# A change to a kernel

A Trainium2 kernel in raw Bass. Each change is traced through the code before it is run; then its result is given, and at the end why.

## The inputs

The reference program's inputs, by name, type and shape:

~~~text
x: float32 [2, 2048, 512]
ctx_768: float32 [2, 128, 384]
g_xattn: float32 [2]
g_ffn: float32 [2]
L0_xattn_Wq: float32 [512, 512]
L0_xattn_bq: float32 [512]
L0_xattn_Wkv: float32 [1024, 384]
L0_xattn_bkv: float32 [1024]
L0_xattn_Wo: float32 [512, 512]
L0_xattn_bo: float32 [512]
L0_ffn_w_router: float32 [512]
L0_ffn_W_qkv: float32 [1536, 512]
L0_ffn_W_out: float32 [512, 512]
L0_ffn_g1: float32 [512]
L0_ffn_g2: float32 [512]
L0_ffn_W1: float32 [1365, 512]
L0_ffn_W2: float32 [1365, 512]
L0_ffn_W3: float32 [512, 1365]
L1_xattn_Wq: float32 [512, 1024]
L1_xattn_Wk: float32 [384, 1024]
L1_xattn_Wv: float32 [384, 1024]
L1_xattn_Wo: float32 [1024, 512]
L1_xattn_bo: float32 [512]
L1_ffn_w1: float32 [2048, 512]
L1_ffn_conv_w: float32 [2048, 1, 3]
L1_ffn_conv_b: float32 [2048]
L1_ffn_w2: float32 [512, 2048]
~~~

## The kernel

This version passes the check below. Parts that the changes do not touch are left out, as marked.

~~~python
from contextlib import ExitStack, contextmanager
import numpy as np
import concourse.bass as bass
from concourse import mybir
ALU = mybir.AluOpType
# ... lines 6 to 11 stand in the diff
P = 128
NB = 2
S = 2048
D = 512
KD = D // P
CTX = 128
DC = 384
KC = DC // P
H = 16
TILE = 512
SUB = TILE // P
LAPS = S // TILE
STEPS = NB * LAPS
HG = 4
GROUPS = H // HG
CAP = 256
HALVES = CAP // P
# ... lines 29 to 39 left out
def stage_semaphores(nc, prefix):
    handles = []
    def sem(name):
        handles.append(nc.alloc_semaphore(name=prefix + name))
        return handles[-1]
    yield sem
    nc.clear_and_free_semaphores(handles)
    nc.all_engine_barrier()
def need(eng, sem, value):
    if not (isinstance(value, int) and value <= 0):
        eng.wait_ge(sem, value)
# ... lines 51 to 66 left out
def is_last(lap, par, n):
    return isinstance(lap, int) and 2 * lap + par >= STEPS - n
def tile_view(x):
    return x.rearrange("(b n c p) d -> b n p c d", b=NB, c=SUB, p=P)
def constants(nc, ctx, io):
    c = {}
    def sb(name, shape, dt):
        c[name] = ctx.enter_context(nc.sbuf_tensor(name, shape, dt))
# ... lines 75 to 80 stand in the diff
    tanhs = ctx.enter_context(nc.semaphore("gates_tanh"))
    with nc.Block() as block:
        @block.sync
        def _(sp):
            for n, name in enumerate(("g_xattn", "g_ffn")):
                sp.dma_start(graw[:, 2 * n:2 * n + 2],
                             io[name].rearrange("(a n) -> a n", a=1).to_broadcast([P, 2])).then_inc(loaded, 16)
        @block.gpsimd
        def _(pool):
            pool.memset(ident[:, :], 0.0).then_inc(made, 1)
            pool.memset(identb[:, :], 0.0).then_inc(made, 1)
# ... lines 92 to 115 stand in the diff
            @block.sync
            def _(sp):
                rows = lambda x: x.rearrange("(k p) n -> p k n", p=P)
                sp.dma_start(cT[:, :, :], rows(io["ctxT"])).then_inc(loaded, 16)
                sp.dma_start(wk[:, :, :], rows(io[L["wk"]])).then_inc(loaded, 16)
                sp.dma_start(wv[:, :, :], rows(io[L["wv"]])).then_inc(loaded, 16)
                if L["bias"]:
                    sp.dma_start(bk[:, :], io["bk0"]).then_inc(loaded, 16)
                    sp.dma_start(bv[:, :], io["bv0"].rearrange("(a n) -> a n", a=1).to_broadcast([P, inner]))\
                      .then_inc(loaded, 16)
            @block.tensor
            def _(pe):
                pe.wait_ge(loaded, 16 * n_loads)
                for n, (kind, a, h) in enumerate(jobs):
                    need(pe, kept, n - 3)
                    for k in range(KC):
                        if kind == "k":
                            mm = pe.matmul(ps[n % 4][:, 0:NB * CTX], wk[:, k, a * P:(a + 1) * P], cT[:, k, :],
                                           start=k == 0, stop=k == KC - 1)
                        else:
                            mm = pe.matmul(ps[n % 4][:, :], cT[:, k, a * CTX:(a + 1) * CTX],
                                           wv[:, k, h * TILE:(h + 1) * TILE], start=k == 0, stop=k == KC - 1)
                    mm.then_inc(made, 1)
            @block.vector
            def _(dve):
                for n, (kind, a, h) in enumerate(jobs):
                    dve.wait_ge(made, n + 1)
                    if kind == "k":
                        out, src = kT[:, a, :, :], ps[n % 4][:, 0:NB * CTX].rearrange("p (b c) -> p b c", b=NB)
                        if L["bias"]:
                            dve.tensor_scalar(out, src, bk[:, a:a + 1], None, ALU.add).then_inc(kept, 1)
                        else:
                            dve.tensor_copy(out, src).then_inc(kept, 1)
                    else:
                        out = V[:, a, h * TILE:(h + 1) * TILE]
                        if L["bias"]:
                            dve.tensor_tensor(out, ps[n % 4][:, :], bv[:, h * TILE:(h + 1) * TILE], ALU.add)\
# ... lines 153 to 158 stand in the diff
    QG = QT // GROUPS
    HT = P // dh
    name = L["name"]
    scale = float(dh) ** -0.5
# ... lines 163 to 184 stand in the diff
            N2 = [sb(f"xn2_{i}", [P, SUB, D]) for i in range(2)]
            rt = [sb(f"router{i}", [P, SUB]) for i in range(2)]
            junk = sb("junk", [P, D])
            tgf = cst["gates"][:, 2:3]
        else:
            N2 = [sb(f"xq_{i}", [P, SUB, D], BF16) for i in range(2)]
            N8 = sb("xq8", [P, SUB, D], I8)
            xn = sb("xn2", [P, SUB, D])
            am = sb("amax", [P, SUB])
            ra = sb("ramax", [P, SUB])
            rt = [sb(f"rs{i}", [P, SUB]) for i in range(2)]
            zb, zf, zeroed, edges = sb("zero_row", [1, D], BF16), sb("zero", [1, 1]), sem("zeroed"), sem("edges")
        st2, mv2 = sb("stats2", [P, SUB, BN]), sb("mv2", [P, SUB, 2])
        var2, rstd2 = sb("var2", [P, SUB]), sb("rstd2", [P, SUB])
        SC = ctx.enter_context(nc.psum_tensor(name + "SC", [P, HG, TILE], F32))
        PJ = ctx.enter_context(nc.psum_tensor(name + "PJ", [P, TILE], F32))
# ... lines 201 to 207 stand in the diff
        stored = [sem(f"stored{i}") for i in range(2)]
# ... lines 209 to 226 stand in the diff
            rows = lambda x: x.rearrange("(k p) n -> p k n", p=P)
            def load_x(lap, par):
                sp.dma_start(X[par][:, :, :], x_dr[par, lap]).then_inc(x_in[par], 16)
            for par in range(2):
                sp.sem_inc(stored[par], 48)
            load_x(0, 0)
            sp.dma_start(wq[:, :, :], rows(io[L["wq"]])).then_inc(w_in, 16)
            if L["bias"]:
                sp.dma_start(bq[:, :], io["bq0"]).then_inc(w_in, 16)
            load_x(0, 1)
            sp.dma_start(wo[:, :, :], rows(io[L["wo"]])).then_inc(b_in, 16)
            sp.dma_start(bo[:, :], io[L["bo"]].rearrange("(a n) -> a n", a=1).to_broadcast([P, D])).then_inc(b_in, 16)
            if post == "route":
                sp.dma_start(wr[:, :], io["w_router"].rearrange("(a n) -> a n", a=1).to_broadcast([P, D]))\
                  .then_inc(b_in, 16)
            if post == "quantise":
# ... lines 243 to 247 left out
                sp.wait_ge(edges, 16 * 4 * NB)
# ... lines 249 to 262 left out
            def step(lap, par):
                n = 2 * lap + par
                if not is_last(lap, par, 3):
# ... lines 266 to 268 left out
                sp.dma_start(R[par][:, :, :], x_dr[par, lap]).then_inc(r_in[par], 16)
                if not (isinstance(lap, int) and n == 0):
                    store(lap - 1 + par, par ^ 1)
            run_steps(sp, step, 2)
            store(LAPS - 1, 1)
            for par in range(2):
# ... lines 275 to 281 stand in the diff
            pool.wait_ge(b_in, 48 if post == "route" else 32)
            pool.tensor_scalar(bo[:, :], bo[:, :], tg, None, ALU.mult).then_inc(bo_ok, 1)
            def ln_rstd(n):
                pool.wait_ge(ln_var, n + 1)
                pool.tensor_tensor(rstd[:, :], var[:, :], cst["minus_half"][:, :], ALU.pow).then_inc(ln_rs, 1)
            def post_rstd(n, c):
                pool.wait_ge(p_var, SUB * n + c + 1)
                pool.tensor_tensor(rstd2[:, c:c + 1], var2[:, c:c + 1], cst["minus_half"][:, 0:1], ALU.pow)\
# ... lines 290 to 293 left out
            def step(lap, par):
# ... lines 295 to 298 left out
                for c in range(SUB):
                    if not first:
                        post_rstd(n - 1, c)
                    if c < 2:
                        if c == 0:
                            pool.wait_ge(r_in[par], 16 * (lap + 1))
                        for i in (2 * c, 2 * c + 1):
                            pool.tensor_tensor(R[par][:, i, :], R[par][:, i, :], bo[:, :], ALU.add)\
# ... lines 307 to 311 left out
        def _(act):
            act.wait_ge(b_in, 48 if post == "route" else 32)
            for k in range(QT):
                act.activation(wo[:, k, :], wo[:, k, :], ACT.Copy, scale=tg).then_inc(wo_ok, 1)
            def keep_xT(n, par, c):
                act.wait_ge(x_tr, SUB * n + c + 1)
                act.activation(xT[par][:, :, c * P:(c + 1) * P], TX[:, :, :], ACT.Copy).then_inc(x_te, 1)
# ... lines 319 to 327 stand in the diff
                keep_q(0, m)
            for c in range(SUB):
                keep_xT(1, 1, c)
            def step(lap, par):
                n = 2 * lap + par
                for j in range(GROUPS):
                    if j >= 2 and not is_last(lap, par, 2):
                        keep_xT(n + 2, par, 2 * (j - 2))
                    for g in range(HG):
                        act.wait_ge(s_mm, H * n + HG * j + g + 1)
                        act.activation(pr[:, g, :], SC[:, g, :], ACT.Exp, scale=scale).then_inc(s_ex, 1)
                    if not is_last(lap, par, 1):
                        for t in range(QG):
                            keep_q(n + 1, QG * j + t)
# ... lines 342 to 345 left out
        def _(pe):
# ... lines 347 to 353 left out
            def project_q(n, par, m):
                pe.wait_ge(x_te, SUB * (n + 1))
                need(pe, q_ev, QT * n + m)
                for k in range(KD):
                    mm = pe.matmul(PJ[:, :], wq[:, k, m * P:(m + 1) * P], xT[par][:, k, :],
                                   start=k == 0, stop=k == KD - 1)
                mm.then_inc(q_mm, 1)
            def project_out(n, par, c):
                pe.wait_ge(o_ok, QT * (n + 1))
                for k in range(QT):
                    mm = pe.matmul(PJ[:, :], oT[par][:, k, c * P:(c + 1) * P], wo[:, k, :],
                                   start=k == 0, stop=k == QT - 1)
# ... lines 366 to 368 left out
            pe.wait_ge(w_in, 32 if L["bias"] else 16)
            for m in range(QT):
                project_q(0, 0, m)
            for c in range(SUB):
                transpose_x(1, 1, c)
            def step(lap, par):
                n = 2 * lap + par
                first = isinstance(lap, int) and n == 0
                last = is_last(lap, par, 1)
                for j in range(GROUPS):
# ... lines 379 to 388 stand in the diff
                            pe.wait_ge(wo_ok, QT)
                        if not last or j == 0:
                            pe.wait_ge(q_ev, QT * (n + 1) + QG * j)
# ... lines 392 to 429 stand in the diff
                project_out(STEPS - 1, 1, c)
        @block.vector
        def _(dve):
            def ln_stats(n, lap, par):
                dve.wait_ge(x_in[par], 16 * (lap + 1))
# ... lines 435 to 440 left out
                dve.tensor_scalar(var[:, :], mv[:, :, 1], LN_EPS, None, ALU.add).then_inc(ln_var, 1)
            def ln_apply(n, par):
                dve.wait_ge(ln_rs, n + 1)
                for c in range(SUB):
                    dve.tensor_scalar(X[par][:, c, :], X[par][:, c, :], mv[:, c, 0:1], rstd[:, c:c + 1],
                                      ALU.subtract, ALU.mult).then_inc(ln_x, 1)
            def add_out(n, lap, par, c):
                dve.wait_ge(w_mm, SUB * n + c + 1)
                dve.wait_ge(biased, SUB * n + c + 1)
                dve.tensor_tensor(R[par][:, c, :], PJ[:, :], R[par][:, c, :], ALU.add).then_inc(fin, 1)
# ... lines 451 to 455 left out
                dve.tensor_scalar(var2[:, c:c + 1], mv2[:, c, 1:2], LN_EPS, None, ALU.add).then_inc(p_var, 1)
            def route(n, lap, par, c):
# ... lines 458 to 461 left out
                dve.tensor_scalar(N2[par][:, c, :], R[par][:, c, :], mv2[:, c, 0:1], rstd2[:, c:c + 1],
                                  ALU.subtract, ALU.mult).then_inc(p_xn, 1)
# ... lines 464 to 466 left out
                dve.scalar_tensor_tensor(out=R[par][:, c, :], in0=N2[par][:, c, :], scalar=tgf, in1=R[par][:, c, :],
                                         op0=ALU.mult, op1=ALU.add).then_inc(p_done, 1)
            def quantise(n, lap, par, c):
# ... lines 470 to 473 left out
                dve.tensor_scalar(xn[:, c, :], R[par][:, c, :], mv2[:, c, 0:1], rstd2[:, c:c + 1],
                                  ALU.subtract, ALU.mult).then_inc(p_xn, 1)
# ... lines 476 to 480 left out
                   .then_inc(p_ra, 1)
                dve.wait_ge(p_ra, 2 * k - 1)
                dve.reciprocal(ra[:, c:c + 1], rt[par][:, c:c + 1]).then_inc(p_ra, 1)
                dve.wait_ge(p_ra, 2 * k)
                dve.tensor_scalar(N8[:, c, :], xn[:, c, :], ra[:, c:c + 1], None, ALU.mult).then_inc(p_i8, 1)
# ... lines 486 to 496 stand in the diff
                ahead = not is_last(lap, par, 2)
# ... lines 498 to 529 stand in the diff
            run_steps(dve, step, 2)
            for c in range(SUB):
                add_out(STEPS - 1, LAPS - 1, 1, c)
                finish(STEPS - 1, LAPS - 1, 1, c)
LAYER0 = dict(name="A_", dh=32, inner=512, bias=True, gate=0, wk="WkT0", wv="WvT0", wq="WqT0", wo="WoT0", bo="bo0",
              x="x", out="x1_d", post="route")
LAYER1 = dict(name="D_", dh=64, inner=1024, bias=False, gate=1, wk="Wk1", wv="Wv1", wq="Wq1", wo="Wo1", bo="bo1",
              x="x1_d", out="x3_d", post="quantise")
def layout(a):
    a = {k: np.asarray(v) for k, v in a.items()}
    c = np.ascontiguousarray
    kv = a["L0_xattn_Wkv"].reshape(H, 2, 32, DC)
    bkv = a["L0_xattn_bkv"].reshape(H, 2, 32)
    return {
        "x": c(a["x"].reshape(NB * S, D)), "ctxT": c(a["ctx_768"].reshape(NB * CTX, DC).T),
        "g_xattn": a["g_xattn"], "g_ffn": a["g_ffn"],
        "WqT0": c(a["L0_xattn_Wq"].T), "bq0": c(a["L0_xattn_bq"].reshape(KD, P).T), "WoT0": c(a["L0_xattn_Wo"].T), "bo0": a["L0_xattn_bo"],
        "WkT0": c(kv[:, 0].reshape(D, DC).T), "WvT0": c(kv[:, 1].reshape(D, DC).T),
        "bk0": c(bkv[:, 0].reshape(KD, P).T), "bv0": c(bkv[:, 1].reshape(D)),
# ... lines 549 to 555 stand in the diff
    }
def choose_tokens(nc, io, cst, idx, xs, base, prefetch):
    NC = S // P
    with stage_semaphores(nc, "B_") as sem, ExitStack() as ctx:
        sb = lambda n, s, d=F32: ctx.enter_context(nc.sbuf_tensor("B_" + n, s, d))
        s_row, s_rc = sb("s_row", [P, NB, S]), sb("s_rc", [NB * NC, P])
        s_col, parts, rank = sb("s_col", [P, NB * NC]), sb("parts", [P, NB * NC, 3]), sb("rank", [P, NB * NC])
        junk, junk2 = sb("junk", [P, S], BF16), sb("junk2", [P, P], BF16)
        before, places = sb("before", [P, P]), sb("places", [P, CAP])
        tokf, tok = sb("tokf", [P, NB * NC, 2]), sb("tok", [P, NB * NC, 2], BF16)
        hot = sb("hot", [P, NC, CAP], BF16)
        idf, idg = sb("idf", [P, NB * HALVES, 2]), sb("idg", [P, NB * HALVES])
        tps = ctx.enter_context(nc.psum_tensor("B_tps", [P, NB * NC], F32))
        ips = ctx.enter_context(nc.psum_tensor("B_ips", [P, NB * HALVES, 2], F32))
        loaded, rows, turned, cols = sem("consts"), sem("rows"), sem("turned"), sem("cols")
        zeroed, counted, ranked, hots = sem("zeroed"), sem("counted"), sem("ranked"), sem("hots")
        found, conv, ready, got = sem("found"), sem("conv"), sem("idx_ready"), sem("gathered")
        with nc.Block() as block:
            @block.sync
            def _(sp):
                sp.dma_start(s_rc[:, :], io["scores_d"].rearrange("(c p) -> c p", p=P)).then_inc(rows, 16)
                for b in range(NB):
                    sp.dma_start(s_row[:, b, :], io["scores_d"][b * S:(b + 1) * S].rearrange("(a n) -> a n", a=1)
                                 .to_broadcast([P, S])).then_inc(rows, 16)
                sp.dma_start(before[:, :], io["c_before"]).then_inc(loaded, 16)
                sp.dma_start(places[:, :], io["c_places"].to_broadcast([P, CAP])).then_inc(loaded, 16)
                sp.dma_start(tokf[:, :, :], io["c_tok"]).then_inc(loaded, 16)
                prefetch(sp)
            @block.tensor
            def _(pe):
                pe.wait_ge(rows, 16 * (1 + NB))
                pe.transpose(tps[:, :], s_rc[:, :], cst["ident"][0:NB * NC, 0:NB * NC]).then_inc(turned, 1)
                for b in range(NB):
                    pe.wait_ge(hots, NC * (b + 1))
                    for h in range(HALVES):
                        for c in range(NC):
                            mm = pe.matmul(ips[:, b * HALVES + h, :], hot[:, c, h * P:(h + 1) * P],
                                           tok[:, b * NC + c, :], start=c == 0, stop=c == NC - 1)
                    mm.then_inc(found, 1)
            @block.vector
            def _(dve):
                dve.memset(parts[:, :, :], 0.0).then_inc(zeroed, 1)
                dve.wait_ge(turned, 1)
                dve.tensor_copy(s_col[:, :], tps[:, :]).then_inc(cols, 1)
                dve.wait_ge(loaded, 48)
# ... lines 601 to 603 left out
                for b in range(NB):
                    for c in range(NC):
# ... lines 606 to 613 left out
                        dve.scalar_tensor_tensor(out=junk2[:, :], in0=s_row[:, b, c * P:(c + 1) * P], scalar=own,
                                                 in1=before[:, :], op0=ALU.is_equal, op1=ALU.mult,
                                                 accum_out=parts[:, n, 2:3]).then_inc(counted, 1)
# ... lines 617 to 625 left out
                dve.wait_ge(found, NB)
                dve.tensor_copy(idf[:, :, :], ips[:, :, :]).then_inc(conv, 1)
                dve.wait_ge(conv, 1)
                dve.scalar_tensor_tensor(out=idg[:, :], in0=idf[:, :, 0], scalar=float(P), in1=idf[:, :, 1],
                                         op0=ALU.mult, op1=ALU.add).then_inc(conv, 1)
# ... lines 631 to 633 left out
            def _(pool):
                pool.wait_ge(ready, 1)
                for n in range(NB * HALVES):
                    for out, src in ((xs, "xn2_d"), (base, "x1_d")):
                        pool.indirect_dma_start(out[:, n, :], None, io[src], bass.IndirectOffsetOnAxis(
                            ap=idx[:, n:n + 1], axis=0)).then_inc(got, 16)
                pool.wait_ge(got, 16 * 2 * NB * HALVES)
def choice_layer(nc, io, cst):
    NS = NB * HALVES
    HD = D // H
    QT = D // P
    scale = float(HD) ** -0.5
    tgf = cst["gates"][:, 2:3]
    with stage_semaphores(nc, "C_") as sem, ExitStack() as ctx:
        sb = lambda n, s, d=F32: ctx.enter_context(nc.sbuf_tensor("C_" + n, s, d))
        idx = sb("idx", [P, NS], mybir.dt.uint32)
        xs, base = sb("xs", [P, NS, D]), sb("base", [P, NS, D])
# ... lines 651 to 655 left out
        def prefetch(sp):
            rows = lambda x: x.rearrange("(k p) n -> p k n", p=P)
            for n, g in enumerate(("g1", "g2")):
                sp.dma_start(gf[:, n, :], io[g].rearrange("(a n) -> a n", a=1).to_broadcast([P, D])).then_inc(w_in, 16)
            sp.dma_start(maskf[:, :, :], io["c_masks"]).then_inc(w_in, 16)
            sp.dma_start(wqkv[:, :, :], rows(io["WqkvT"])).then_inc(w_in, 16)
            sp.dma_start(wout[:, :, :], rows(io["WoutT"])).then_inc(w_in, 16)
            sp.dma_start(w1[:, :, :], rows(io["W1T"])).then_inc(w_in, 16)
            sp.dma_start(w2[:, :, :], rows(io["W2T"])).then_inc(w_in, 16)
# ... lines 665 to 668 left out
        qT, kT, V = wide[:, 0:QT, :], wide[:, QT:2 * QT, :], wide[:, 2 * QT:3 * QT, :]
        gT = wide
        ss, rs = sb("ss", [P, NS]), sb("rs", [P, NS])
        PS = ctx.enter_context(nc.psum_tensor("C_PS", [P, 8, TILE], F32))
        w3_in = sem("w3_in")
        def norm_dve(dve, x, g, tag, stat, ve, sc, out):
# ... lines 675 to 678 left out
            dve.tensor_scalar(ss[:, :], ss[:, :], 1.0 / D, RMS_EPS, ALU.mult, ALU.add).then_inc(ve, 1)
# ... lines 680 to 683 left out
        def norm_pool(pool, ve, sc):
            pool.wait_ge(ve, 1)
            pool.tensor_tensor(rs[:, :], ss[:, :], cst["minus_half"][:, 0:NS], ALU.pow).then_inc(sc, 1)
# ... lines 687 to 692 left out
        stat, ve, sc, out, turned, kept = (sem("1" + n) for n in ("stat", "var", "rstd", "normed", "turned", "hT"))
        made, ev = sem("qkv_made"), sem("qkv_kept")
        with nc.Block() as block:
            @block.sync
            def _(sp):
                full = (MF - 1) * P
                sp.dma_start(w3[:, 0:MF - 1, :], io["W3T"][0:full, :].rearrange("(k p) n -> p k n", p=P))\
                  .then_inc(w3_in, 16)
                sp.dma_start(w3[0:DFF - full, MF - 1, :], io["W3T"][full:DFF, :]).then_inc(w3_in, 16)
            @block.vector
            def _(dve):
                dve.wait_ge(w_in, 16 * 7)
                norm_dve(dve, xs, 0, "1", stat, ve, sc, out)
                dve.tensor_copy(mask[:, :, :], maskf[:, :, :]).then_inc(ve, 1)
            @block.gpsimd
            def _(pool):
                norm_pool(pool, ve, sc)
            @block.tensor
            def _(pe):
                pe.wait_ge(w_in, 16 * 7)
                transpose_pe(pe, out, turned)
                for n in range(3 * QT):
                    pe.wait_ge(kept, KD)
# ... lines 716 to 725 left out
                    mm.then_inc(made, 1)
            @block.scalar
            def _(act):
                for k in range(KD):
                    act.wait_ge(turned, k + 1)
                    act.activation(hT[:, k, :], PS[:, k, :], ACT.Copy).then_inc(kept, 1)
                for n in range(3 * QT):
                    act.wait_ge(made, n + 1)
                    act.activation(wide[:, n, :], PS[:, n % 8, :], ACT.Copy).then_inc(ev, 1)
        units = [(b, j) for b in range(NB) for j in range(QT)]
        W = CAP + P
        with ExitStack() as c2:
            sb2 = lambda n, s, d=F32: c2.enter_context(nc.sbuf_tensor("C_" + n, s, d))
            oT = hT
            mx, m2 = sb2("mx", [P, HALVES, HG]), sb2("m2", [P, HALVES, P], BF16)
            mT, pr, rz = sb2("mT", [P, CAP], BF16), sb2("pr", [P, HG, W]), sb2("rz", [P, CAP])
            names = ("m_scores", "m_max", "m_hi", "m_lo", "m_turned", "mT_ready", "s_made", "probs", "pv", "rz", "oT",
                     "m2_zeroed")
            m_mm, m_mx, m_hi, m_lo, m_tr, m_te, s_mm, s_ex, pv, z_r, o_ok, m2z = (sem("2" + n) for n in names)
            mps = PS[:, 6, 0:CAP // 2].bitcast(BF16)
            up, lo = mask[:, 0, :], mask[:, 1, :]
            with nc.Block() as block:
                @block.tensor
                def _(pe):
                    identb = cst["identb"]
                    rows = lambda g: slice(g * HD, (g + 1) * HD)
                    for n, (b, j) in enumerate(units):
                        q = qT[:, j, b * CAP:(b + 1) * CAP]
                        k = kT[:, j, b * CAP:(b + 1) * CAP]
                        if n:
                            pe.wait_ge(s_ex, HG * n)
# ... lines 757 to 766 left out
                        pe.wait_ge(m_lo, n + 1)
                        if n:
                            pe.wait_ge(m_te, n)
# ... lines 770 to 772 left out
                        pe.wait_ge(m_te, n + 1)
                        for g in range(HG):
# ... lines 775 to 781 left out
                            pe.matmul(PS[:, g, CAP:W], identb[:, :], lo, start=False, stop=True).then_inc(s_mm, 1)
                        pe.wait_ge(s_ex, HG * (n + 1))
                        if n:
                            pe.wait_ge(o_ok, n)
# ... lines 786 to 791 left out
                        mm.then_inc(pv, 1)
                @block.scalar
                def _(act):
                    for n in range(len(units)):
                        for g in range(HG):
                            act.wait_ge(s_mm, HG * n + g + 1)
                            if n:
                                act.wait_ge(pv, n)
                            act.activation(pr[:, g, :], PS[:, g, 0:W], ACT.Exp, scale=scale).then_inc(s_ex, 1)
# ... lines 801 to 822 left out
        made, added, based = sem("o_made"), sem("o_added"), sem("o_based")
        stat, ve, sc, out, turned, kept = (sem("3" + n) for n in ("stat", "var", "rstd", "normed", "turned", "hT"))
        with nc.Block() as block:
            @block.tensor
            def _(pe):
                for n in range(NS):
                    for k in range(KD):
                        mm = pe.matmul(PS[:, 4 + n, :], hT[:, k, n * P:(n + 1) * P], wout[:, k, :],
                                       start=k == 0, stop=k == KD - 1)
                    mm.then_inc(made, 1)
                transpose_pe(pe, out, turned)
            @block.vector
            def _(dve):
                for n in range(NS):
                    dve.wait_ge(made, n + 1)
                    dve.tensor_tensor(xs[:, n, :], PS[:, 4 + n, :], xs[:, n, :], ALU.add).then_inc(added, 1)
                    dve.scalar_tensor_tensor(out=base[:, n, :], in0=PS[:, 4 + n, :], scalar=tgf, in1=base[:, n, :],
                                             op0=ALU.mult, op1=ALU.add).then_inc(based, 1)
                dve.wait_ge(added, NS)
                norm_dve(dve, xs, 1, "3", stat, ve, sc, out)
            @block.gpsimd
            def _(pool):
                norm_pool(pool, ve, sc)
            @block.scalar
            def _(act):
                for k in range(KD):
                    act.wait_ge(turned, k + 1)
                    act.activation(hT[:, k, :], PS[:, k, :], ACT.Copy).then_inc(kept, 1)
# ... lines 851 to 875 left out
                def _(act):
                    for m in range(MF):
                        w = min(P, DFF - m * P)
                        act.wait_ge(made1, m + 1)
                        if m >= 2:
                            act.wait_ge(gated, m - 1)
                        act.activation(sg[0:w, m % 2, :], PS[0:w, m % 2, :], ACT.Silu).then_inc(silu, 1)
                @block.vector
                def _(dve):
                    for m in range(MF):
                        w = min(P, DFF - m * P)
                        dve.wait_ge(silu, m + 1)
                        dve.wait_ge(made2, m + 1)
                        dve.tensor_tensor(gT[0:w, m, :], PS[0:w, 2 + m % 2, :], sg[0:w, m % 2, :], ALU.mult)\
                           .then_inc(gated, 1)
                    for n in range(NS):
                        dve.wait_ge(made3, n + 1)
                        dve.scalar_tensor_tensor(out=base[:, n, :], in0=PS[:, 4 + n, :], scalar=tgf, in1=base[:, n, :],
                                                 op0=ALU.mult, op1=ALU.add).then_inc(summed, 1)
                @block.gpsimd
                def _(pool):
                    for n in range(NS):
                        pool.wait_ge(summed, n + 1)
                        pool.indirect_dma_start(io["x1_d"], bass.IndirectOffsetOnAxis(ap=idx[:, n:n + 1], axis=0),
                                                base[:, n, :], None).then_inc(put, 16)
                    pool.wait_ge(put, 16 * NS)
# ... lines 902 to 912 left out
def ternary_layer(nc, io, cst):
    MEAN = {"w1": DH2 * D, "w2": DH2 * D}
    tg = cst["gates"][:, 3:4]
    with stage_semaphores(nc, "E_") as sem, ExitStack() as ctx:
        sb = lambda n, s, d=F32: ctx.enter_context(nc.sbuf_tensor("E_" + n, s, d))
        w1q, w2q = sb("w1q", [P, KD, DH2], BF16), sb("w2q", [P, MC, D], BF16)
        cw, cb, mean = sb("cw", [P, MC, 3]), sb("cb", [P, MC]), sb("mean", [P, 2])
        with ExitStack() as c1:
# ... lines 921 to 923 left out
            loaded = [sem(f"w_loaded{i}") for i in range(2)]
# ... lines 925 to 928 left out
                def _(sp):
                    sp.dma_start(wf[0][:, :].rearrange("p (k n) -> p k n", k=KD),
                                 io["w1T"].rearrange("(k p) n -> p k n", p=P)).then_inc(loaded[0], 16)
                    sp.dma_start(wf[1][:, :].rearrange("p (k n) -> p k n", k=MC),
                                 io["w2T"].rearrange("(k p) n -> p k n", p=P)).then_inc(loaded[1], 16)
                    sp.dma_start(cw[:, :, :], io["conv_w"]).then_inc(small, 16)
                    sp.dma_start(cb[:, :], io["conv_b"]).then_inc(small, 16)
                @block.tensor
                def _(pe):
                    for i in range(2):
                        pe.wait_ge(summed, i + 1)
                        pe.matmul(sps[:, i, 0:1], cst["ones"][:, :], tot[:, i:i + 1], start=True, stop=True)\
                          .then_inc(spread, 1)
# ... lines 942 to 984 left out
        sp_mm, q8, qb, o_mm, o_ok = sem("ru_spread"), sem("y_int8"), sem("y_bf16"), sem("out_made"), sem("out_added")
# ... lines 986 to 993 left out
        block = ctx.enter_context(nc.Block())
# ... lines 995 to 1025 left out
        def _(pe):
            identb, ident = cst["identb"], cst["ident"]
# ... lines 1028 to 1090 left out
        def _(pool):
            def step(lap, par):
                n = 2 * lap + par
                pool.wait_ge(hh_ok, n + 1)
                for m in range(MC):
                    need(pool, t2, MC * n + m - NBUF + 1)
                    pool.tensor_tensor(hs[m % NBUF][:, 0:TILE + 2:TILE + 1], hh[:, m, :], cst["ones"][:, 0:2],
                                       ALU.mult).then_inc(h_halo, 1)
            run_steps(pool, step, 1, front=2)
        @block.scalar
        def _(act):
# ... lines 1102 to 1114 left out
            def step(lap, par):
                n = 2 * lap + par
                first = isinstance(lap, int) and n == 0
                for m in range(MC + 1):
                    if m < MC:
                        act.wait_ge(h_s, MC * n + m + 1)
                        need(act, sil, MC * n + m - NBUF + 1)
                        act.activation(cv[m % NBUF][:, :], hs[m % NBUF][:, 1:TILE + 1], ACT.Identity,
                                       bias=cb[:, m:m + 1], scale=cw[:, m, 1:2]).then_inc(cen, 1)
# ... lines 1124 to 1210 left out
def program(nc, io):
    with ExitStack() as ctx:
        cst = constants(nc, ctx, io)
# ... lines 1214 to 1221 left out
    arrays, io = {}, {}
# ... lines 1223 to 1225 left out
        io[name] = nc.dram_tensor(f"in_{name}", a.shape, mybir.dt.from_np(a.dtype), kind="ExternalInput").ap()
    for name, shape, dt in (("x1_d", [NB * S, D], F32), ("xn2_d", [NB * S, D], F32), ("scores_d", [NB * S], F32),
                            ("x3_d", [NB * S, D], F32), ("xq_d", [NB, S + 2, D], BF16), ("rs_d", [NB, S + 2], F32)):
        io[name] = nc.dram_tensor(name, shape, dt, kind="Internal").ap()
# ... lines 1230 to 1233 left out
~~~

## The check

Each version is built for the chip and then run in the instruction-level simulator with its race detector on. The run must end, and the outputs must be finite and agree with the reference within bounds. A version can fail by a data race, a semaphore race, a deadlock, NaN or inf, wrong values, a read of memory that it has not written, or a refusal by the build. The simulator fills memory that was never written with NaN and refuses most reads of bytes that still belong to an earlier tile.

## Change 1, to the kernel above

~~~diff
--- before.py
+++ after.py
@@ -6,6 +6,7 @@
 ACT = mybir.ActivationFunctionType
 AX = mybir.AxisListType
 F32 = mybir.dt.float32
+F32R = mybir.dt.float32r
 BF16 = mybir.dt.bfloat16
 I8 = mybir.dt.int8
 I32 = mybir.dt.int32
@@ -75,6 +76,7 @@
         return c[name]
     ident, identb = sb("ident", [P, P], F32), sb("identb", [P, P], BF16)
     ones, minus = sb("ones", [P, P], F32), sb("minus", [P, P], BF16)
+    pick = sb("pick", [P, HG, P], BF16)
     half = sb("minus_half", [P, SUB], F32)
     graw, gates = sb("gates_raw", [P, 4], F32), sb("gates", [P, 4], F32)
     made, loaded = ctx.enter_context(nc.semaphore("const_made")), ctx.enter_context(nc.semaphore("gates_loaded"))
@@ -92,24 +94,35 @@
             pool.memset(ones[:, :], 1.0).then_inc(made, 1)
             pool.memset(minus[:, :], -1.0).then_inc(made, 1)
             pool.memset(half[:, :], -0.5).then_inc(made, 1)
-            pool.wait_ge(made, 5)
+            pool.memset(pick[:, :, :], -1.0).then_inc(made, 1)
+            pool.wait_ge(made, 6)
             for m in (ident, identb):
                 pool.affine_select(out=m[:, :], in_=m[:, :], compare_op=ALU.not_equal, fill=1.0, base=0,
                                    pattern=[[-1, P]], channel_multiplier=1).then_inc(made, 1)
+            pool.affine_select(out=pick[:, :, :], in_=pick[:, :, :], compare_op=ALU.is_ge, fill=0.0, base=0,
+                               pattern=[[-P // HG, HG], [0, P]], channel_multiplier=1).then_inc(made, 1)
+            pool.wait_ge(made, 9)
+            pool.affine_select(out=pick[:, :, :], in_=pick[:, :, :], compare_op=ALU.is_ge, fill=0.0, base=1,
+                               pattern=[[P // HG, HG], [0, P]], channel_multiplier=-1).then_inc(made, 1)
         @block.scalar
         def _(act):
             act.wait_ge(loaded, 32)
             act.activation(gates[:, :], graw[:, :], ACT.Tanh).then_inc(tanhs, 1)
     return c
-def context_stage(nc, io, L, kT, V):
+def context_stage(nc, io, sem, L, kh, kl, V):
     inner, MT = L["inner"], L["inner"] // P
     NV = inner // TILE
-    with stage_semaphores(nc, L["name"]) as sem, ExitStack() as ctx:
+    with ExitStack() as ctx:
         sb = lambda n, s, d=F32: ctx.enter_context(nc.sbuf_tensor(L["name"] + n, s, d))
         cT, wk, wv = sb("ctxT", [P, KC, NB * CTX]), sb("wk", [P, KC, inner]), sb("wv", [P, KC, inner])
         bk, bv = sb("bk", [P, MT]), sb("bv", [P, inner])
+        kT = sb("kT", [P, MT, NB, CTX])
         ps = [ctx.enter_context(nc.psum_tensor(L["name"] + f"kv_ps{n}", [P, TILE], F32)) for n in range(4)]
-        loaded, made, kept = sem("kv_loaded"), sem("kv_made"), sem("kv_kept")
+        loaded, made, kept, high, low = (sem("kv_" + n) for n in ("loaded", "made", "kept", "high", "low"))
+        padded = L["dh"] < P // 2
+        places = [(slice(r * L["dh"], (r + 1) * L["dh"]), r) for r in range(P // L["dh"])] if padded \
+            else [(slice(0, P), 0)]
+        n_zero = 2 if padded else 0
         jobs = [("k", m, 0) for m in range(MT)] + [("v", b, n) for b in range(NB) for n in range(NV)]
         n_loads = 5 if L["bias"] else 3
         with nc.Block() as block:
@@ -153,6 +166,21 @@
                                .then_inc(kept, 1)
                         else:
                             dve.tensor_copy(out, ps[n % 4][:, :]).then_inc(kept, 1)
+                for i, (rows, r) in enumerate(places):
+                    dve.wait_ge(high, n_zero + i + 1)
+                    dve.tensor_tensor(kl[rows, :, :, r, :], kT[rows, :, :, :], kh[rows, :, :, r, :].bitcast(F32),
+                                      ALU.subtract).then_inc(low, 1)
+            @block.gpsimd
+            def _(pool):
+                if padded:
+                    pool.memset(kh[:, :, :, :, :].bitcast(F32), 0.0).then_inc(high, 1)
+                    pool.memset(kl[:, :, :, :, :].bitcast(F32), 0.0).then_inc(high, 1)
+            @block.scalar
+            def _(act):
+                act.wait_ge(kept, MT)
+                need(act, high, n_zero)
+                for rows, r in places:
+                    act.activation(kh[rows, :, :, r, :], kT[rows, :, :, :], ACT.Copy).then_inc(high, 1)
 def attention(nc, io, cst, L):
     dh, inner = L["dh"], L["inner"]
     QT = inner // P
@@ -163,22 +191,24 @@
     tg = cst["gates"][:, L["gate"]:L["gate"] + 1]
     with stage_semaphores(nc, name) as sem, ExitStack() as ctx:
         sb = lambda n, s, d=F32: ctx.enter_context(nc.sbuf_tensor(name + n, s, d))
-        kT, V = sb("kT", [P, QT, NB, CTX]), sb("V", [P, NB, inner])
-        context_stage(nc, io, L, kT, V)
+        KZ = HT if dh < P // 2 else 1
+        kh, kl = (sb(n, [P, QT, NB, KZ, CTX], F32R) for n in ("k_high", "k_low"))
+        V = sb("V", [P, NB, inner])
+        context_stage(nc, io, sem, L, kh, kl, V)
         wq, wo = sb("wq", [P, KD, inner]), sb("wo", [P, QT, D])
         bq, bo = sb("bq", [P, QT]), sb("bo", [P, D])
         X = [sb(f"x{i}", [P, SUB, D]) for i in range(2)]
         R = [sb(f"res{i}", [P, SUB, D]) for i in range(2)]
         xT = [sb(f"xT{i}", [P, KD, TILE]) for i in range(2)]
-        qT = sb("qT", [P, QT, TILE])
+        qh, ql = sb("q_high", [P, QT, TILE], F32R), sb("q_low", [P, QT, TILE], F32R)
         oT = [sb(f"oT{i}", [P, QT, TILE]) for i in range(2)]
         pr = sb("probs", [P, HG, TILE])
         rz = sb("rz", [P, TILE])
         stats, mv = sb("stats", [P, SUB, BN]), sb("mv", [P, SUB, 2])
         var, rstd = sb("var", [P, SUB]), sb("rstd", [P, SUB])
-        mx = sb("mx", [P, HG, SUB])
-        m2 = sb("m2", [P, QG, SUB, P], BF16)
-        mT = sb("mT", [P, QG, TILE], BF16)
+        mx = sb("mx", [P, SUB, HG])
+        m2 = sb("m2", [P, SUB, P], BF16)
+        mT = sb("mT", [P, TILE], BF16)
         post = L["post"]
         if post == "route":
             wr = sb("w_router", [P, D])
@@ -201,7 +231,7 @@
         TX = ctx.enter_context(nc.psum_tensor(name + "TX", [P, KD, P], F32))
         OB = ctx.enter_context(nc.psum_tensor(name + "OB", [P, TILE], F32))
         ZB = ctx.enter_context(nc.psum_tensor(name + "ZB", [P, TILE], F32))
-        mps = ZB[:, 0:QG * TILE // 2].bitcast(BF16).rearrange("p (t n) -> p t n", t=QG)
+        mps = ZB[:, 0:TILE // 2].bitcast(BF16)
         w_in, b_in = sem("w_in"), sem("b_in")
         sp_passed, dve_passed = sem("sp_passed"), sem("dve_passed")
         x_in, r_in = [sem(f"x_in{i}") for i in range(2)], [sem(f"r_in{i}") for i in range(2)]
@@ -209,18 +239,20 @@
         wo_ok, bo_ok, m2z = sem("wo_scaled"), sem("bo_scaled"), sem("m2_zeroed")
         ln_st, ln_mv, ln_var, ln_rs, ln_x = (sem(n) for n in ("ln_stats", "ln_mv", "ln_var", "ln_rstd", "ln_x"))
         x_tr, x_te = sem("x_transposed"), sem("xT_ready")
-        q_mm, q_ev = sem("q_made"), sem("q_ready")
+        q_mm, q_hi, q_ev = sem("q_made"), sem("q_high"), sem("q_ready")
         m_mm, m_mx, m_hi, m_lo, m_tr, m_te = (sem(n) for n in (
             "m_scores", "m_max", "m_hi", "m_lo", "m_transposed", "mT_ready"))
         s_mm, s_ex = sem("s_made"), sem("probs_ready")
-        pv, z_r, o_ok = sem("pv_made"), sem("rz_ready"), sem("oT_ready")
+        z_mm, pv, z_r, o_ok = sem("z_made"), sem("pv_made"), sem("rz_ready"), sem("oT_ready")
         w_mm, fin, biased = sem("out_made"), sem("x_added"), sem("res_biased")
         p_st, p_mv, p_var, p_rs, p_xn, p_done = (sem(n) for n in (
             "post_stats", "post_mv", "post_var", "post_rstd", "post_xn", "post_done"))
         p_am, p_ra, p_i8, p_bf = (sem(n) for n in ("post_amax", "post_ramax", "post_int8", "post_bf16"))
         x_dr, out_dr = tile_view(io[L["x"]]), tile_view(io[L["out"]])
-        def heads_of(j, t):
-            return [(t * HT + r, slice(r * dh, (r + 1) * dh), slice(r * dh, r * dh + 2)) for r in range(HT)]
+        def heads_of(t):
+            return [(t * HT + r, slice(0, P) if KZ > 1 else slice(r * dh, (r + 1) * dh), r if KZ > 1 else 0)
+                    for r in range(HT)]
+        PV = P // HG
         block = ctx.enter_context(nc.Block())
         @block.sync
         def _(sp):
@@ -275,7 +307,7 @@
                 sp.wait_ge(stored[par], 48 * (LAPS + 1))
         @block.gpsimd
         def _(pool):
-            pool.memset(m2[:, :, :, :], 0.0).then_inc(m2z, 1)
+            pool.memset(m2[:, :, :], 0.0).then_inc(m2z, 1)
             if post == "quantise":
                 pool.memset(zb[:, :], 0.0).then_inc(zeroed, 1)
                 pool.memset(zf[:, :], 0.0).then_inc(zeroed, 1)
@@ -319,9 +351,9 @@
             def keep_q(n, m):
                 act.wait_ge(q_mm, QT * n + m + 1)
                 if L["bias"]:
-                    act.activation(qT[:, m, :], PJ[:, :], ACT.Identity, bias=bq[:, m:m + 1]).then_inc(q_ev, 1)
+                    act.activation(qh[:, m, :], PJ[:, :], ACT.Identity, bias=bq[:, m:m + 1]).then_inc(q_hi, 1)
                 else:
-                    act.activation(qT[:, m, :], PJ[:, :], ACT.Copy).then_inc(q_ev, 1)
+                    act.activation(qh[:, m, :], PJ[:, :], ACT.Copy).then_inc(q_hi, 1)
             for c in range(SUB):
                 keep_xT(0, 0, c)
             for m in range(QT):
@@ -379,10 +411,17 @@
                     pe.wait_ge(q_ev, QT * n + QG * (j + 1))
                     need(pe, s_ex, H * n + HG * j)
                     for t in range(QG):
+                        i = QG * j + t
                         for c in range(SUB):
-                            for g, f, _ in heads_of(j, t):
-                                mm = pe.matmul(SC[:, g, c * P:(c + 1) * P], qT[f, QG * j + t, c * P:(c + 1) * P],
-                                               kT[f, QG * j + t, par, :], start=True, stop=True)
+                            toks = slice(c * P, (c + 1) * P)
+                            if KZ > 1:
+                                mm = pe.matmul(SC[:, c, :], qh[:, i, toks],
+                                               kh[:, i, par, :, :].rearrange("p h x -> p (h x)"),
+                                               start=True, stop=True)
+                            else:
+                                for g, f, _ in heads_of(t):
+                                    mm = pe.matmul(SC[:, g, toks], qh[f, i, toks],
+                                                   kh[f, i, par, 0, :], start=True, stop=True)
                     mm.then_inc(m_mm, 1)
                     if not first:
                         if j == 0:
@@ -392,38 +431,41 @@
                         else:
                             pe.wait_ge(fin, SUB * (n - 1) + j)
                         project_out(n - 1, par ^ 1, j)
-                    pe.wait_ge(m_lo, QG * (GROUPS * n + j + 1))
+                    pe.wait_ge(m_lo, GROUPS * n + j + 1)
                     need(pe, o_ok, QT * n + QG * j)
-                    for t in range(QG):
-                        for c in range(SUB):
-                            mm = pe.transpose(mps[:, t, c * P:(c + 1) * P], m2[:, t, c, :], cst["identb"][:, :])
+                    for c in range(SUB):
+                        mm = pe.transpose(mps[:, c * P:(c + 1) * P], m2[:, c, :], cst["identb"][:, :])
                     mm.then_inc(m_tr, 1)
                     if j >= 2 and not is_last(lap, par, 2):
                         transpose_x(n + 2, par, 2 * (j - 2))
                     pe.wait_ge(m_te, GROUPS * n + j + 1)
                     for t in range(QG):
-                        for g, f, _ in heads_of(j, t):
-                            pe.matmul(SC[:, g, :], kT[f, QG * j + t, par, :], qT[f, QG * j + t, :],
-                                      start=True, stop=False)
-                        for g, _, f in heads_of(j, t):
-                            pe.matmul(SC[:, g, :], cst["minus"][f, :], mT[f, t, :], start=False, stop=True)\
+                        i = QG * j + t
+                        for g, f, z in heads_of(t):
+                            for k, q, start in ((kh, qh, True), (kl, qh, False), (kh, ql, False)):
+                                pe.matmul(SC[:, g, :], k[f, i, par, z, :], q[f, i, :], start=start, stop=False)
+                            pe.matmul(SC[:, g, :], cst["pick"][:, g, :], mT[:, :], start=False, stop=True)\
                               .then_inc(s_mm, 1)
                     if not last:
                         if not first:
                             pe.wait_ge(fin, SUB * (n - 1) + j + 1)
-                        for t in range(QG):
-                            project_q(n + 1, par ^ 1, QG * j + t)
+                        project_q(n + 1, par ^ 1, QG * j)
                     if j >= 2 and not is_last(lap, par, 2):
                         transpose_x(n + 2, par, 2 * (j - 2) + 1)
+                    pe.wait_ge(s_ex, H * n + HG * (j + 1))
+                    for g in range(HG):
+                        mm = pe.matmul(ZB[g * PV:(g + 1) * PV, :], cst["ones"][:, 0:PV], pr[:, g, :],
+                                       start=True, stop=True)
+                    mm.then_inc(z_mm, 1)
                     for t in range(QG):
-                        pe.wait_ge(s_ex, H * n + HG * j + HT * (t + 1))
                         need(pe, o_ok, QT * n + QG * j + t)
-                        for g, f, _ in heads_of(j, t):
-                            h = HG * j + g
-                            pe.matmul(OB[f, :], V[:, par, h * dh:(h + 1) * dh], pr[:, g, :], start=True, stop=True)
-                        for g, f, _ in heads_of(j, t):
-                            mm = pe.matmul(ZB[f, :], cst["ones"][:, 0:dh], pr[:, g, :], start=True, stop=True)
+                        for g in range(HG):
+                            v = (HG * j + g) * dh + t * PV
+                            mm = pe.matmul(OB[g * PV:(g + 1) * PV, :], V[:, par, v:v + PV], pr[:, g, :],
+                                           start=True, stop=True)
                         mm.then_inc(pv, 1)
+                        if t == 0 and QG > 1 and not last:
+                            project_q(n + 1, par ^ 1, QG * j + 1)
             run_steps(pe, step, 2)
             for c in range(SUB):
                 pe.wait_ge(fin, SUB * (STEPS - 2) + SUB if c == 0 else SUB * (STEPS - 1) + c)
@@ -486,11 +528,22 @@
                 dve.wait_ge(p_i8, k)
                 dve.tensor_copy(N2[par][:, c, :], N8[:, c, :]).then_inc(p_done, 1)
             finish = route if post == "route" else quantise
+            def keep_q_low(n, m):
+                dve.wait_ge(q_hi, QT * n + m + 1)
+                if L["bias"]:
+                    dve.scalar_tensor_tensor(out=ql[:, m, :], in0=PJ[:, :], scalar=bq[:, m:m + 1],
+                                             in1=qh[:, m, :].bitcast(F32), op0=ALU.add, op1=ALU.subtract)\
+                       .then_inc(q_ev, 1)
+                else:
+                    dve.tensor_tensor(ql[:, m, :], PJ[:, :], qh[:, m, :].bitcast(F32), ALU.subtract)\
+                       .then_inc(q_ev, 1)
             ln_stats(0, 0, 0)
             ln_apply(0, 0)
             ln_stats(1, 0, 1)
             ln_apply(1, 1)
             dve.wait_ge(m2z, 1)
+            for m in range(QT):
+                keep_q_low(0, m)
             def step(lap, par):
                 n = 2 * lap + par
                 first = isinstance(lap, int) and n == 0
@@ -498,32 +551,35 @@
                 for j in range(GROUPS):
                     k = GROUPS * n + j + 1
                     dve.wait_ge(m_mm, k)
-                    dve.tensor_reduce(mx[:, :, :], SC[:, :, :].rearrange("p g (c x) -> p g c x", x=CTX),
+                    dve.tensor_reduce(mx[:, :, :], SC[:, :, :].rearrange(
+                        "p c (g x) -> p c g x" if KZ > 1 else "p g (c x) -> p c g x", x=CTX),
                                       AX.X, ALU.max).then_inc(m_mx, 1)
                     dve.wait_ge(m_mx, k)
                     need(dve, m_tr, k - 1)
-                    parts = [(mx[:, t * HT:(t + 1) * HT, :].rearrange("p r c -> p c r"),
-                              m2[:, t, :, :].rearrange("p c (r x) -> p c r x", r=HT)) for t in range(QG)]
-                    for m, d in parts:
-                        dve.tensor_copy(d[:, :, :, 0], m).then_inc(m_hi, 1)
-                    dve.wait_ge(m_hi, QG * k)
-                    for m, d in parts:
-                        dve.tensor_tensor(d[:, :, :, 1], m, d[:, :, :, 0], ALU.subtract).then_inc(m_lo, 1)
+                    m = m2[:, :, :].rearrange("p c (g x) -> p c g x", g=HG)
+                    dve.tensor_copy(m[:, :, :, 0], mx[:, :, :]).then_inc(m_hi, 1)
+                    dve.wait_ge(m_hi, k)
+                    dve.tensor_tensor(m[:, :, :, 1], mx[:, :, :], m[:, :, :, 0], ALU.subtract).then_inc(m_lo, 1)
                     if not first and j:
                         finish(n - 1, lap - 1 + par, par ^ 1, j - 1)
                     dve.wait_ge(m_tr, k)
-                    dve.tensor_copy(mT[:, :, :], mps).then_inc(m_te, 1)
+                    dve.tensor_copy(mT[:, :], mps).then_inc(m_te, 1)
                     if not first:
                         add_out(n - 1, lap - 1 + par, par ^ 1, j)
                     if ahead and j == 0:
                         ln_stats(n + 2, lap + 1, par)
                     if ahead and j == 1:
                         ln_apply(n + 2, par)
+                    last = is_last(lap, par, 1)
+                    if not last:
+                        keep_q_low(n + 1, QG * j)
+                    dve.wait_ge(z_mm, k)
+                    dve.reciprocal(rz[:, :], ZB[:, :]).then_inc(z_r, 1)
+                    dve.wait_ge(z_r, k)
                     for t in range(QG):
-                        i = QT * n + QG * j + t + 1
-                        dve.wait_ge(pv, i)
-                        dve.reciprocal(rz[:, :], ZB[:, :]).then_inc(z_r, 1)
-                        dve.wait_ge(z_r, i)
+                        if t and not last:
+                            keep_q_low(n + 1, QG * j + t)
+                        dve.wait_ge(pv, QT * n + QG * j + t + 1)
                         dve.tensor_tensor(oT[par][:, QG * j + t, :], OB[:, :], rz[:, :], ALU.mult).then_inc(o_ok, 1)
                 if not first:
                     finish(n - 1, lap - 1 + par, par ^ 1, SUB - 1)
@@ -549,7 +605,7 @@
         "w_router": a["L0_ffn_w_router"], "WqkvT": c(a["L0_ffn_W_qkv"].T), "WoutT": c(a["L0_ffn_W_out"].T),
         "g1": a["L0_ffn_g1"], "g2": a["L0_ffn_g2"], "W1T": c(a["L0_ffn_W1"].T), "W2T": c(a["L0_ffn_W2"].T),
         "W3T": c(a["L0_ffn_W3"].T),
-        "Wq1": a["L1_xattn_Wq"], "Wk1": a["L1_xattn_Wk"], "Wv1": a["L1_xattn_Wv"], "Wo1": a["L1_xattn_Wo"],
+        "Wq1": a["L1_xattn_Wq"], "Wk1": a["L1_xattn_Wk"], "Wv1": a["L1_xattn_Wv"], "Wo1": c(a["L1_xattn_Wo"].reshape(GROUPS, HG, 2, 32, D).transpose(0, 2, 1, 3, 4).reshape(H * 64, D)),
         "bo1": a["L1_xattn_bo"],
         "w1T": c(a["L1_ffn_w1"].T), "w2T": c(a["L1_ffn_w2"].T), "conv_w": c(a["L1_ffn_conv_w"].reshape(MC, P, 3).transpose(1, 0, 2)),
         "conv_b": c(a["L1_ffn_conv_b"].reshape(MC, P).T),
~~~

### Trace

1. Hunks in order.
- `F32R` is defined.
- `constants`: new SBUF `pick` [P, 4, 128] bf16, one more memset, wait `made` 6, two `affine_select` on `pick` with a wait on `made` 9 between them.
- `context_stage`: takes the caller's `sem`, `kT` becomes local, new semaphores `high` and `low`, new `places` and `n_zero`.
- DVE writes `kl`, Pool zeroes `kh`/`kl` when padded, ACT writes `kh`.
- `attention`: `kh`, `kl` [P, QT, NB, KZ, CTX] F32R; `qT` becomes `qh`, `ql`; `mx`, `m2`, `mT` reshaped.
- `mps` is `ZB[:, 0:256]` as bf16.
- New `q_hi`, `z_mm`; new `heads_of`; `PV` = 32.
- `m2` memset reshaped; `keep_q` writes `qh` and raises `q_hi`.
- PE: max pass by chunk, four transposes, three score matmuls plus a `pick` matmul, `ZB` once per group, `OB` in 32-row blocks, second `project_q` moved.
- DVE: `keep_q_low` raises `q_ev`; max split, reciprocal once per group.
- `Wo1` rows permuted.

2. Numbers. Layer 0: dh 32, QT 4, QG 1, HT 4, KZ 4, padded. Layer 1: dh 64, QT 8, QG 2, HT 2, KZ 1, not padded.

3. `made` count. Lines 90-91 give 2, three memsets give 5, `pick` gives 6. Two identity selects and the first `pick` select give 9, so the second select waits for the first. No race.

4. What does `pick` hold? Read `affine_select` as the identity case fixes it: value = base + channel_multiplier·p + pattern, the input is kept where the comparison holds, `fill` goes elsewhere (p − i ≠ 0 keeps 0, the diagonal gets 1).
- First select: `-P // HG` = −32, value p − 32g ≥ 0, so rows p ≥ 32g keep −1.
- Second select: 1 − p + 32g ≥ 0, so p ≤ 32g + 1.
- Rows 32g and 32g+1 hold −1. `m2` viewed `p c (g x)` with x = 32 has the high part at column 32g and the low part at 32g+1; after the transpose those are the rows of `mT`. The match is exact, and other rows of `mT` come from the zero memset.

5. `context_stage` ordering. `jobs` lists k jobs first, so `act.wait_ge(kept, MT)` covers all of `kT`. Layer 0: Pool raises `high` to 2, ACT waits for 2 before its first increment, then gives 3..6. DVE waits `n_zero + i + 1` = 3..6, which covers the memset of `kl` and the write of `kh` rows 32i..32i+31. ACT increments come only after 2, so each value has one meaning. Layer 1: ACT gives 1, DVE waits 1. DVE's own `kT` writes are covered through `kept` → ACT → `high`. All operands of one instruction start on the same partition. `low` is never waited on, and the `stage_semaphores` barrier is gone; what remains is the end of the `nc.Block()`. In `choice_layer`, ACT writes `hT` in one block and the next block's PE reads it at `PS[:, 4 + n, :]`... with `oT = hT` and no wait printed, which points to a block end ordering engines, but the Trainium skill does not say. This stays a risk: `wq`, `X` reuse the bytes of the freed `cT`, `kT`.

6. Do the semaphore names clash? `kv_*` names are distinct from the attention names. Three more semaphores in attention is small against the 256 on the core, of which some are reserved.

7. SBUF, layer 1, KiB per partition. Old: `kT` 8, `qT` 16. New: `kh`+`kl` 16, `qh`+`ql` 32, so +24; `m2` and `mT` drop 2 together, `pick` adds 1. Total: `kh`/`kl` 16, `V` 8, `wq` 16, `wo` 16, `bo` 2, `X` 16, `R` 16, `xT` 16, q 32, `oT` 32, `pr` 8, `rz` 2, `m2`+`mT` 2, `N2` 8, `N8` 2, `xn` 8, `zb` 1 = 201. Constants: `ident` 512, `identb` 256, `ones` 512, `minus` 256, `pick` 1024, small 48 = 2608 B. In bytes: 201·1024 = 205,824, plus 2,608 = 208,432, plus small statistics: `bq` 32, `stats`, `st2` about 96 each (BN not printed), `mx` 64, others about 200, under 600. About 209,000 against the roughly 208 KiB = 212,992 B that the Trainium skill page "SBUF — State Buffer" gives as usable. It fits with about 4,000 B left. Layer 0: `kh`/`kl` 32, `V` 4, `wq` 8, `wo` 8, `X`, `R`, `xT` 48, q 16, `oT` 16, `pr` 8, `N2` 16, rest about 12: far below.

8. PSUM: `SC` 4 banks, `PJ`, `TX`, `OB`, `ZB` one each, 8 in all, unchanged.

9. `PJ` readers. For the q projections, ACT reads after `q_mm`, DVE after `q_hi`, so they never overlap. PE rewrites after `q_ev` ≥ QT·n+m or `fin`. Layer 1, n=0, j=0: `project_q(1,·,0)` needs `q_ev` 8, given by the prologue. `project_q(1,·,1)` needs 9, from `keep_q_low(1,0)`, which DVE runs before `z_mm` 1; ACT's `keep_q(1,0)` follows four exps that PE has already released. `keep_q_low(1,1)` waits `q_hi` 10, and PE issues that projection after `pv` 1 without needing `o_ok` 1. PE then waits `o_ok` 1, which DVE gave before `keep_q_low(1,1)`. No cycle. Prologue: `keep_q_low(0,m)` after `ln_apply(1,1)`, which waits only on DMA and Pool's `ln_rs`; those Pool lines are partly left out.

10. `project_out` at step n, group j waits `q_ev` ≥ QT(n+1)+QG·j: at n=1, j=1, layer 1 that is 18, meaning `keep_q_low(2,1)` finished reading `PJ`. Last step: j=0 waits 64, reached by step 6; later groups wait `fin`.

11. `qh`/`ql` overwrite. `qh[:, m]` is rewritten after `q_mm`, raised by a matmul issued after that group's score matmuls; the page "TensorE: Matmul & The Clock Gate" states that matmuls complete in program order. For t=1 likewise. The DVE's earlier read of `qh` precedes via `q_ev`.

12. `ZB`. The sum matmul follows `m_te` k, so the `mT` copy is done. The next transposes need `o_ok` QT·n+QG·j, which follows `z_r`. `rz` rewrite for group k+1 follows `z_mm` k+1, which follows that `o_ok` wait. `pr` rewrite needs `s_mm`, raised after the earlier `OB` matmuls. Each of these closes.

13. `SC`. Layer 0 max pass writes bank c with [tokens, 4 heads × 128], zero padding isolating each head; `p c (g x)` matches. The score pass waits `m_te`, after the reduce. One group per bank, `start` first only. Layer 1 uses row tiles at 0 and 64 into different banks g; the `pick` matmul with all 128 rows follows into the same bank, as an accumulating full-array matmul.

14. Values. `OB` block g, trip t holds head 4j+g features 32t..32t+31; k index 2j+t. `Wo1` is reordered (j, t, g, 32): matches. Layer 0: v = (4j+g)·32, unchanged order. `ZB` blocks hold head g sums on the same rows.

15. Legality. Column tile at partition 96 with 32 columns was already used in layer 0. F32R is new: ACT and DVE write it as SBUF output, and the DVE readers bitcast to F32. The padded memsets write `kh`/`kl` through `.bitcast(F32)` while F32R matmuls read those bytes. The page "PSUM — Partial Sum Buffer" notes float32r matmuls force the full column group; all of them here have 128 output rows. Whether the build accepts an F32R operand produced by an F32 write, the Trainium skill does not say.

16. Weighing. No printed line gives a certain fault. The risks are a build refusal over the F32 memset into F32R operands, the narrow SBUF margin, and the lost barrier after `context_stage`. The riskiest ordered new access is the PE rewrite of `PJ`, closed by `need(pe, q_ev, QT * n + m)`. A pass is forecast, with refusal the main alternative.

Verdict before the run: it passes the check (chance of passing: 57 in 100).

### Result

The version passed the check.

## Why change 1 passed

A near version failed with a data race:

~~~text
PsumBankConflict: PSUM bank conflict (core 0): PE WRITE(D_SC) and the earlier PE WRITE(D_SC) both use PSUM bank 0, partitions 0-31, and nothing orders them: the earlier instruction is PE instruction #2284 and engine PE is only synchronized with PE instructions through #2279. PSUM collision: two Tensor Engine matmuls from different row tiles (stationary operands at SBUF partitions 0 and 64, tiling mode 64x128) write the same PSUM bank quadrant (partitions 0-127 and 0-127) without ordering. The PE array runs different row tiles of one tiling mode concurrently; on trn2 this is NRT error 1004 (PSUM_COLLISION) at 4 or more fp32 columns per matmul and silently wrong sums at 1-2 columns.
[cut]
~~~

From that version to this one:

~~~diff
--- before.py
+++ after.py
@@ -421,5 +421,5 @@
                             else:
                                 for g, f, _ in heads_of(t):
-                                    mm = pe.matmul(SC[:, c, g * CTX:(g + 1) * CTX], qh[f, i, toks],
+                                    mm = pe.matmul(SC[:, g, toks], qh[f, i, toks],
                                                    kh[f, i, par, 0, :], start=True, stop=True)
                     mm.then_inc(m_mm, 1)
@@ -552,5 +552,6 @@
                     k = GROUPS * n + j + 1
                     dve.wait_ge(m_mm, k)
-                    dve.tensor_reduce(mx[:, :, :], SC[:, :, :].rearrange("p c (g x) -> p c g x", x=CTX),
+                    dve.tensor_reduce(mx[:, :, :], SC[:, :, :].rearrange(
+                        "p c (g x) -> p c g x" if KZ > 1 else "p g (c x) -> p c g x", x=CTX),
                                       AX.X, ALU.max).then_inc(m_mx, 1)
                     dve.wait_ge(m_mx, k)
~~~

The weakest place is the max pass of layer 1, where KZ = 1 and `heads_of` gives `f` = partitions 0-63 and 64-127. The matmuls of `qh[f, i, toks]` with `kh[f, i, par, 0, :]` therefore run as two row tiles with stationary operands at partitions 0 and 64, each writing 128 output partitions.

The rule comes from the message and agrees with the Trainium skill page "PSUM — Partial Sum Buffer": different row tiles of one tiling mode must not write one bank × quadrant without ordering.

The near version wrote `SC[:, c, g * CTX:(g + 1) * CTX]`, so the bank was the chunk `c`. For c = 0, heads 0 and 1 both wrote bank 0, at columns 0-127 and 128-255, back to back with no wait. This fits the message: `D_SC` is layer 1, bank 0, operands at 0 and 64, tiling 64x128. The message gives only the id #2284, so that pair is likely, not named.

This version writes `SC[:, g, toks]`, so the bank is the head: of the 64-row matmuls, banks 0 and 2 receive only row tile 0, banks 1 and 3 only row tile 64. The reduce view `p g (c x) -> p c g x` keeps `mx` in chunk-then-head order. Layer 0 keeps `SC[:, c, :]` safely, because its zero-padded operands span all 128 partitions. The chip is not run.

The trace in hindsight. Step 13 decided it: in layer 1 the row tiles at 0 and 64 write different banks g. Step 16 named the `PJ` rewrite as riskiest, while the near version broke at `SC`.

Step 5 says "`wq`, `X` reuse the bytes of the freed `cT`, `kT`" as a fact, but no addresses are printed, and its block-end ordering was a guess. Step 5's `choice_layer` example is also loose: the PE that writes `PS[:, 4 + n, :]` does not stand in the block after the printed ACT writes of `hT`, and the code that fills `oT = hT` in between is left out. Step 6 miscounts: `attention` now holds seven more semaphores, the five `kv_*` ones plus `q_hi` and `z_mm`, not three; the total still has to fit in the 256 on the core, of which some are reserved. Step 7 estimated BN, which is not printed; the tile shapes it sums are printed. Step 9 rested on left-out Pool lines. The sums 201 KiB, 2,608 B and 208,432 B recount correctly.

The pass settles the build doubts over the F32 memsets into F32R tensors and the SBUF margin. It also shows no race reported after `context_stage`, in the simulator only.

To carry over. When a change re-lays a PSUM output written by matmuls whose operands start at different partitions (row tiles, such as 0 and 64), check which index selects the bank. For matmuls of one tiling mode, each bank × quadrant must receive one row tile only, or a wait or an explicit drain must separate the writes; disjoint columns are not enough.
